# A change to a kernel

A Trainium2 kernel in raw Bass. Each change is traced through the code before it is run; then its result is given, and at the end why.

## The inputs

From the reference program:

~~~python
kernel_name = 'mk_audio_tower_d1_tok_aud1d256_r4_f6013a'
~~~

The reference program's inputs, by name, type and shape:

~~~text
x: float32 [16, 4000]
L0_attn_Wq: float32 [64, 512]
L0_attn_Wk: float32 [64, 512]
L0_attn_Wv: float32 [64, 512]
L0_attn_Wo: float32 [512, 64]
L0_ffn_sW1: float32 [64, 64]
L0_ffn_sb1: float32 [64]
L0_ffn_sW2: float32 [64, 128]
L0_ffn_sb2: float32 [128]
L0_ffn_sW3: float32 [128, 64]
L0_ffn_sb3: float32 [64]
L0_ffn_eW1: float32 [4, 64, 128]
L0_ffn_eb1: float32 [4, 128]
L0_ffn_eW2: float32 [4, 128, 64]
L0_ffn_eb2: float32 [4, 64]
L0_ffn_eW3: float32 [4, 64, 64]
L0_ffn_eb3: float32 [4, 64]
L0_ffn_gW: float32 [64, 4]
L0_ffn_gb: float32 [4]
~~~

## The kernel

This version passes the check below. Parts that the changes do not touch are left out, as marked.

~~~python
from contextlib import ExitStack
import numpy as np
import concourse.bass as bass
from concourse import mybir
ALU = mybir.AluOpType
ACT = mybir.ActivationFunctionType
F32 = mybir.dt.float32
F16 = mybir.dt.float16
I32 = mybir.dt.int32
AX_X = mybir.AxisListType.X
NB, NS = 16, 4000
UP, WIN = 4, 64
HOP = WIN // UP
NW = (UP * (NS - 1) + 1 - WIN) // WIN + 1
P = (NW + 1) // 2
TAP = 2 * HOP + 3
TAPS = 36
NBIN = WIN // 2 + 1
F, H, E = WIN, 8, 4
R = F // 2
NG = NB // 2
TB = 2 * P
TG = 2 * TB
QSCALE = 64.0
SCORE_SCALE = float(F) ** 0.5 / QSCALE
# ... lines 26 to 31 stand in the diff
    for name, n in sizes:
# ... lines 33 to 39 stand in the diff
                   ("b1", E + 1), ("b2", 3), ("gb", E), ("b3", 2 * F)])
NV = 4 * E + 2
KV = 72
def constants():
    a = -0.75
    cf = np.zeros((128, NCF), np.float32)
    for c in range(2):
        for i in range(HOP):
            for j in range(UP):
                for k in range(4):
# ... lines 50 to 58 stand in the diff
            cf[c * WIN + n, at + NBIN + k - 1] = 0.5 * np.sin(2 * np.pi * n * k / WIN)
    for r in range(4):
        at = CF["fold4"][0] + r * R
        for k in range(R):
            cf[k, at + k] += 1
            cf[R, at + k] -= 2 if k else 1
            if k:
                cf[F - k, at + k] += 1
    for c in range(2):
        for v in range(2, 4):
            cf[c * NV + v * E:c * NV + v * E + E, CF["minus_low"][0]] = -1
        cf[c * NV + 4 * E + 1, CF["minus_low"][0]] = -1
    ch = np.zeros((128, NCH), np.float16)
    ch[:, slice(*CH["ident"])] = np.eye(128)
    for pair in range(2):
        for c in range(2):
            for v in range(2):
                for e in range(2):
                    at = CH["spread"][0] + (2 * pair + c) * 128 + e * F
                    ch[c * NV + v * E + 2 * pair + e, at:at + F] = 1
    return cf, ch
def build(nc, x, cf_in, ch_in, wa_in, wf_in, out, y_dram):
    with ExitStack() as ctx:
        def sb(name, shape, dt=F32):
            return ctx.enter_context(nc.sbuf_tensor(name, shape, dt))
        def sem(name):
            return ctx.enter_context(nc.semaphore(name))
        cf = sb("cf", [128, NCF])
        ch = sb("ch", [128, NCH], F16)
        wa = sb("wa", [F, NWA])
        wf = sb("wf", [128, NWF])
        area = sb("area", [128, 3 * NB * P + 2 * NB * F])
        tapsT = area[:, 0:NB * P]
        poly = area[:, NB * P:2 * NB * P]
        gauss = area[:, 2 * NB * P:3 * NB * P]
        spec2 = area[0:P, 3 * NB * P:].rearrange("p (t f) -> p t f", f=F)
        H1 = area[:, 0:2 * (E + 1) * TG].rearrange("p (s e n) -> p s e n", s=2, e=E + 1)
        H2 = area[:, 2 * (E + 1) * TG:2 * (E + 4) * TG].rearrange("p (s k n) -> p s k n", s=2, k=3)
        square7 = sb("square7", [128, NB * P])
        mag = sb("mag", [P, NB * 2, NBIN + 1])
        masked = sb("masked", [P, NB * 2, NBIN])
        dist = sb("dist", [P, NB * 2, NBIN])
        tok = sb("tok", [P, NB * 2, F])
        norm = sb("norm", [P, 8, NB * 2])
        xn = sb("xn", [P, NB * 2, R])
# ... lines 104 to 110 stand in the diff
        scoreW = sb("scoreW", [128, H, 2, R], F16)
        scoreP = sb("scoreP", [128, 2, 4, R], F16)
        outW = sb("outW", [128, 2, F])
        XT = sb("XT", [128, 3, TG], F16)
        YP = sb("YP", [128, 2, 2, 2, TG], F16)
        YS = sb("YS", [128, 3, H, TG], F16)
        probs = sb("probs", [P, 3, 4, TB])
        ZS = sb("ZS", [128, 2, 2, TG])
        h2 = sb("h2", [P, NB * 2, F])
# ... lines 120 to 124 left out
        X2T = sb("X2T", [128, NG, TG], F16)
# ... lines 126 to 130 left out
        gt = sb("gt", [P, 5, NB, E])
        gs = sb("gs", [P, 8, NB])
        w16 = sb("w16", [P, NB, KV], F16)
        WT = sb("WT", [KV, NB, P], F16)
        H2r = sb("H2r", [128, 2, 2, TG])
        res = sb("res", [P, 2, 2, 2, F])
        ps = ctx.enter_context(nc.psum_tensor("ps", [128, 8, 512], F32))
        def half_bank(n, rows, tiles):
            return ps[0:rows, n, :].bitcast(F16)[:, 0:tiles * 128].rearrange("p (t n) -> p t n", t=tiles)
        ident16 = ch[:, slice(*CH["ident"])]
        interp_in, const_in, const16_in, attn_w_in, ffn_w_in = (
# ... lines 142 to 149 stand in the diff
                             "wout_mm", "wout_cp"))
        xn_pool = sem("xn_pool")
        xs0_done, xs_pool, half_set, square_done, rstd_done = (
            sem(s) for s in ("xs0_done", "xs_pool", "half_set", "square_done", "rstd_done"))
        xt_mm, xt_cp, y_mm, y_hi, y_lo = (sem(s) for s in ("xt_mm", "xt_cp", "y_mm", "y_hi", "y_lo"))
        y_out = [[sem(f"y_out{i}_{k}") for k in range(2)] for i in range(2)]
        y_in = [[sem(f"y_in{i}_{k}") for k in range(2)] for i in range(3)]
        yd_mm, yd_hi, yd_lo = (sem(s) for s in ("yd_mm", "yd_hi", "yd_lo"))
        s_mm, s_act, z_mm, z_cp = (sem(s) for s in ("s_mm", "s_act", "z_mm", "z_cp"))
        ao_mm, h2_done = (sem(s) for s in ("ao_mm", "h2_done"))
        mirrored, packed = sem("mirrored"), sem("packed")
        ln_dve, ln_pool, x2s_done, x2t_mm, x2t_cp = (sem(s) for s in ("ln_dve", "ln_pool", "x2s_done", "x2t_mm", "x2t_cp"))
        w1_split, gate_mm, gate_dve, gate_act, b3_hi = (
            sem(s) for s in ("w1_split", "gate_mm", "gate_dve", "gate_act", "b3_hi"))
        route_done, wt_mm, wt_cp = (sem(s) for s in ("route_done", "wt_mm", "wt_cp"))
        l1_mm, l1_act, l1_dve, l2_mm, l2_act = (sem(s) for s in ("l1_mm", "l1_act", "l1_dve", "l2_mm", "l2_act"))
        wb_mm, mix_done, l3_mm, res_done = (
            sem(s) for s in ("wb_mm", "mix_done", "l3_mm", "res_done"))
        out_done = [sem("out_done0"), sem("out_done1")]
# ... lines 169 to 174 stand in the diff
        def stage_read(eng, g, k):
            eng.wait_ge(y_in[g % 3][k], 64 * ((g - 1) // 3 + 1))
# ... lines 177 to 187 stand in the diff
                    stage_read(sp, g - 3, k)
                sp.wait_ge(y_lo, 2 * g + k - 1)
                sp.dma_start(y_dram[g % 3][:, :, k, :], YP[:, g % 2, :, k, :]).then_inc(y_out[g % 2][k], 16)
            def read_back(g, k):
                sp.wait_ge(y_out[g % 2][k], 16 * ((g + 1) // 2))
                if g >= 3:
                    sp.wait_ge(s_mm, 8 * (g - 3) + 4 * (k + 1))
                stage = y_dram[g % 3]
                for hl in range(2):
                    for copy in range(2):
                        row = 64 * hl + R * copy
                        src = bass.AP(stage.tensor, stage.offset + (2 * hl + k) * TG,
                                      [[4 * TG, R], [R * 4 * TG, 4], [1, TG]])
                        sp.dma_start(YS[row:row + R, g % 3, 4 * k:4 * k + 4, :], src).then_inc(y_in[g % 3][k], 16)
# ... lines 202 to 206 left out
            for g in range(NG):
                sp.wait_ge(res_done, g + 1)
                sp.dma_start(out[2 * g:2 * g + 2, 0:NW - 1, :].rearrange("b (p c) f -> p b (c f)", c=2),
                             res[0:P - 1, g % 2].rearrange("p b c f -> p b (c f)")).then_inc(out_done[g % 2], 16)
                sp.dma_start(out[2 * g:2 * g + 2, NW - 1, :].rearrange("(a b) f -> a b f", a=1),
                             res[P - 1:P, g % 2, :, 0, :]).then_inc(out_done[g % 2], 16)
            for k in range(2):
                sp.wait_ge(out_done[k], 32 * (NG // 2))
        @block.tensor
        def _(pe):
            mm = nc.tensor.matmul
            def keep_warm(count):
                for _ in range(count):
# ... lines 220 to 256 stand in the diff
                       wqT[k0:k0 + F, h // 2, :], wkT[k0:k0 + F, h // 2, :].unsqueeze(1).broadcast_to([F, 2, R]),
                       start=True, stop=True)
            t.then_inc(wprod_mm, 1)
            keep_warm(6)
            pe.wait_ge(wv_cp, 1)
            for h in range(H):
                at = R * (h % 4)
                t = mm(ps[at:at + R, 2, (h // 4) * F:(h // 4 + 1) * F], wvT[:, h, :],
                       wa[:, WA["o"][0] + h * F:WA["o"][0] + (h + 1) * F], start=True, stop=True)
            t.then_inc(wout_mm, 1)
            keep_warm(6)
            def x_transpose(g):
                if g == 0:
                    pe.wait_ge(xs0_done, 1)
                    pe.wait_ge(const16_in, 16)
# ... lines 272 to 281 left out
                xt = half_bank(7 if g else 1, 128, 4)
                for i in range(4):
                    for c in range(4):
                        t = nc.tensor.transpose(xt[R * c:R * c + R, i, 0:P], xs[:, 4 * g + i, R * (c % 2):R * (c % 2) + R],
                                                ident16[0:P, 0:P])
                t.then_inc(xt_mm, 1)
            def y_project(g, k):
                pe.wait_ge(xt_cp, g + 1)
                if g == 1:
                    pe.wait_ge(packed, 2)
                else:
                    pe.wait_ge(y_lo, 2 if g == 2 else 2 * g + k - 2)
                for i in range(4):
                    last = mm(ps[R * i:R * i + R, y_bank(g, k), 0:TG], scoreP[:, k, i, :], XT[:, g % 3, :],
                              start=True, stop=True)
                last.then_inc(y_mm, 1)
            def y_pair(p):
                if p == 0:
                    pe.wait_ge(xt_cp, 1)
                    pe.wait_ge(wprod_lo, 1)
                    pe.wait_ge(wout_cp, 1)
                slot = 4 * (p % 2) + 2 * (p // 2)
                mm(ps[:, PAIR_BANK[p], 0:TG], scoreW[:, slot:slot + 2].rearrange("p h r f -> p (h r f)"), XT[:, 0, :],
                   start=True, stop=True).then_inc(yd_mm, 1)
            def scores(n):
                g, t = divmod(n, 8)
                (bb, half), cj = unit_of[t // 2], t % 2
                if g >= 1 and cj == 0 and bb == 0:
                    stage_read(pe, g, half)
                if n >= 2:
                    pe.wait_ge(s_act, n - 1)
                if g == 0:
# ... lines 314 to 320 stand in the diff
                                          XT[F * j:F * j + F, 0, key:key + P],
                                          YS[F * j:F * j + F, 0, 2 * pair + hl, bb * TB:(bb + 1) * TB],
                                          start=(hl == 0), stop=(hl == 1))
                    last.then_inc(s_mm, 1)
                    return
                for j in range(2):
                    for c in range(4):
                        k0, k1 = R * c, min(R * c + R, P)
                        last = mm(ps[k0:k1, 2 * (n % 2) + j, 0:TG].rearrange("p (h n) -> p h n", h=2),
                                  XT[:, g % 3, (2 * bb + cj) * P + k0:(2 * bb + cj) * P + k1],
                                  YS[:, g % 3, 4 * half + 2 * j:4 * half + 2 * j + 2, bb * TB:(bb + 1) * TB],
                                  start=True, stop=True)
                last.then_inc(s_mm, 1)
            def mix(n):
                g, t = divmod(n, 8)
                u, cj = t // 2, t % 2
                bb, half = unit_of[u]
                keys = P - cj
                pe.wait_ge(s_act, n + 1)
# ... lines 340 to 348 stand in the diff
                              start=(cj == 0), stop=(cj == 1))
                last.then_inc(z_mm, 1)
            def attn_out(g):
                pe.wait_ge(z_cp, 4 * g + 4)
                for t in range(4):
                    for half in range(2):
                        for c in range(4):
                            q0, q1 = R * c, min(R * c + R, P)
                            last = mm(ps[q0:q1, 7, t * F:(t + 1) * F], ZS[:, g % 2, half, t * P + q0:t * P + q1],
                                      outW[:, half, :], start=(half == 0), stop=(half == 1))
                last.then_inc(ao_mm, 1)
            def x2_transpose(g):
# ... lines 361 to 365 left out
                for i in range(4):
                    for c in range(4):
                        last = nc.tensor.transpose(xt[R * c:R * c + R, i, 0:P], x2s[:, g % 2, i, R * c:R * c + R],
                                                   ident16[0:P, 0:P])
                last.then_inc(x2t_mm, 1)
            def gates(r):
                bank = 6 + r
# ... lines 373 to 376 left out
                for i in range(NB):
                    row = NB * r + i
                    last = mm(ps[0:P, bank, 2 * i * E:2 * (i + 1) * E],
                              X2T[:, row // 4, (row % 4) * P:(row % 4 + 1) * P],
                              wg[:].rearrange("p k e -> p (k e)"), start=True, stop=True)
                last.then_inc(gate_mm, 1)
            def routing_T(r):
                pe.wait_ge(route_done, r + 1)
                pe.wait_ge(w16_set, 1)
                wt = half_bank(6 + r, KV, 8)
                for b in range(8):
                    last = nc.tensor.transpose(wt[:, b, 0:P], w16[:, 8 * r + b, :], ident16[0:P, 0:P])
                last.then_inc(wt_mm, 1)
            x_transpose(0)
            for p in range(4):
                y_pair(p)
            x_transpose(1)
            for n in range(8 * NG):
                g, t = divmod(n, 8)
# ... lines 396 to 403 stand in the diff
                    y_project(2, n - 7)
                if t == (3 if g == 1 else 1) and 1 <= g < NG - 2:
                    x_transpose(g + 2)
                if t == (4 if g == 1 else 2) and 1 <= g < NG - 2:
                    y_project(g + 2, 0)
                if t == (5 if g == 1 else 4) and 1 <= g < NG - 2:
                    y_project(g + 2, 1)
# ... lines 411 to 422 left out
            def layer1(g, e):
# ... lines 424 to 430 left out
                for k, w in enumerate((w1h, w1l)):
                    for c in range(2):
                        if e < E:
                            last = mm(ps[F * c:F * c + F, n % 3, 0:TG], w[:, e * 128 + F * c:e * 128 + F * c + F],
                                      X2T[:, g, :], start=(k == 0), stop=(k == 1))
                        else:
                            last = mm(ps[F * c:F * c + F, n % 3, 0:TB].rearrange("p (b n) -> p b n", b=2),
# ... lines 438 to 441 left out
            def layer2(g, k):
                if g >= 1 and k == 0:
                    pe.wait_ge(l2_act, 3 * g)
                if k < 2:
# ... lines 446 to 448 left out
                    for j in range(2):
                        e = 2 * k + j
                        last = mm(ps[F * j:F * j + F, 3 + k, 0:TG],
                                  wf[:, WF["w2"][0] + e * F:WF["w2"][0] + (e + 1) * F], H1[:, g % 2, e, :],
                                  start=True, stop=True)
                else:
                    pe.wait_ge(l2_act, 3 * g + 2)
                    pe.wait_ge(l1_dve, 2 * g + 2)
                    for m in range(2):
                        for c in range(2):
                            at = WF["w2s"][0] + F * m
                            last = mm(ps[F * m:F * m + F, 3 + c, 0:TB], wf[F * c:F * c + F, at:at + F],
                                      H1[F * c:F * c + F, g % 2, E, 0:TB], start=True, stop=True)
                last.then_inc(l2_mm, 1)
            def spread(g, k):
# ... lines 464 to 468 left out
                for c in range(2):
                    for e in range(2):
                        at = CH["spread"][0] + (2 * k + c) * 128 + F * e
                        o = ps[F * e:F * e + F, 5, 0:TG].rearrange("p (b c n) -> p b c n", b=2, c=2)[:, :, c, :]
                        last = mm(o, ch[0:KV, at:at + F], WT[:, 2 * g:2 * g + 2, :], start=True, stop=True)
                last.then_inc(wb_mm, 1)
            def layer3(g):
# ... lines 476 to 479 left out
                for t in range(4):
                    b, c = divmod(t, 2)
                    for q0, q1 in ((0, F), (F, P)):
                        mm(ps[q0:q1, OUT_BANK[g], t * F:(t + 1) * F], WT[:, 2 * g + b, q0:q1], b3s[:, c * F:(c + 1) * F],
                           start=True, stop=False)
                    for k in range(3):
                        for q0, q1 in ((0, F), (F, P)):
                            last = mm(ps[q0:q1, OUT_BANK[g], t * F:(t + 1) * F],
# ... lines 488 to 533 left out
        def parts(rows):
            return xs[:, rows, 0:R], xs[:, rows, R:2 * R], xn[:, rows, :]
        dve1_at = {}
        gate_at = {}
        class Steps:
            def __init__(self, eng, s):
                self.eng, self.s, self.n = eng, s, 0
            def done(self, ins):
                ins.then_inc(self.s, 1)
                self.n += 1
                return self.n
            def wait(self, n=None):
                self.eng.wait_ge(self.s, self.n if n is None else n)
# ... lines 547 to 563 stand in the diff
            def peaks(rows):
                return mag[:, rows, NBIN:NBIN + 1].broadcast_to([P, rows.stop - rows.start, NBIN])
            def power(rows, q):
                dve.wait_ge(sq_done, q)
                dve1_at["power", rows.start] = st.done(
                    v.tensor_tensor(spec2[:, rows, 1:NBIN - 1], spec2[:, rows, 1:NBIN - 1],
                                    spec2[:, rows, NBIN:F], ALU.add))
            def over(rows):
                dve1_at["over", rows.start] = st.done(
                    v.scalar_tensor_tensor(masked[:, rows, :], peaks(rows), -ALPHA, mag[:, rows, 0:NBIN],
                                           ALU.mult, ALU.add))
            def distance(rows):
                st.wait(st.done(v.tensor_tensor(masked[:, rows, :], masked[:, rows, :], mag[:, rows, 0:NBIN], ALU.mult)))
                dve1_at["dist", rows.start] = st.done(
                    v.scalar_tensor_tensor(dist[:, rows, :], peaks(rows), -BETA, masked[:, rows, :],
                                           ALU.mult, ALU.add))
            power(first, 1)
            st.wait()
            dve1_at["peak"] = st.done(
                v.tensor_reduce(spec2[:, first, NBIN], spec2[:, first, 0:NBIN], AX_X, ALU.max))
            power(second, 2)
            power(rest, 4)
# ... lines 586 to 592 stand in the diff
            dve.wait_ge(act1, 3)
            distance(first)
            dve.wait_ge(act1, 4)
            distance(others)
            def soft_minimum(rows):
                st.wait()
                dve1_at["token", rows.start] = st.done(
                    v.tensor_tensor(tok[:, rows, 0:NBIN], masked[:, rows, :], dist[:, rows, :], ALU.subtract))
            def total(rows, of):
                st.wait()
                st.done(v.tensor_tensor(norm[:, 1, rows], of[:, rows, 0], of[:, rows, R], ALU.add))
                st.wait(st.done(v.tensor_reduce(norm[:, 0, rows], of[:, rows, 0:NBIN], AX_X, ALU.add)))
                st.done(v.scalar_tensor_tensor(norm[:, 2, rows], norm[:, 0, rows], 2.0, norm[:, 1, rows],
                                               ALU.mult, ALU.subtract))
            def centre(rows):
                st.wait()
                dve1_at["centred", rows.start] = st.done(
                    v.scalar_tensor_tensor(mag[:, rows, 0:NBIN], wide(2, rows, NBIN, norm), -1.0 / F,
                                           tok[:, rows, 0:NBIN], ALU.mult, ALU.add))
# ... lines 612 to 614 left out
            def variance(rows):
                st.wait()
                dve1_at["variance", rows.start] = st.done(
                    v.tensor_scalar(norm[:, 3, rows], norm[:, 2, rows], 1.0 / F, EPS, ALU.mult, ALU.add))
# ... lines 619 to 626 left out
            low = scoreW[F:128].rearrange("p (i s) r f -> p i (s r f)", i=2)
# ... lines 628 to 631 left out
            rows = slice(0, 4)
            dve.wait_ge(rstd_done, 1)
            st.wait(st.done(v.tensor_tensor(xn[:, rows, :], mag[:, rows, 0:R], wide(4, rows, R, norm), ALU.mult)))
# ... lines 635 to 637 left out
            def x_take(g):
                dve.wait_ge(xt_mm, g + 1)
                if g >= 3:
                    dve.wait_ge(s_mm, 8 * (g - 2))
                v.tensor_copy(XT[:, g % 3, :].rearrange("p (t n) -> p t n", t=4),
                              half_bank(7 if g else 1, 128, 4)[:, :, 0:P]).then_inc(xt_cp, 1)
            def y_take(g, k):
# ... lines 645 to 648 left out
                if g >= 2:
                    v.tensor_copy(YP[:, g % 2, 0, k, :], ps[:, y_bank(g, k), 0:TG]).then_inc(y_hi, 1)
                dve.wait_ge(y_hi, m + 1)
                v.tensor_tensor(YP[:, g % 2, 1, k, :], ps[:, y_bank(g, k), 0:TG], YP[:, g % 2, 0, k, :],
                                ALU.subtract).then_inc(y_lo, 1)
            def z_take(g, u):
                bb, half = unit_of[u]
# ... lines 656 to 658 left out
                v.tensor_copy(ZS[:, g % 2, half, bb * TB:(bb + 1) * TB],
                              ps[:, 4 + bb, half * TB:(half + 1) * TB]).then_inc(z_cp, 1)
            def add_attention(g):
                rows = slice(4 * g, 4 * g + 4)
                dve.wait_ge(ao_mm, g + 1)
                dve.wait_ge(mirrored, 2)
                v.scalar_tensor_tensor(h2[:, rows, :], ps[0:P, 7, 0:4 * F].rearrange("p (t f) -> p t f", f=F), 0.0,
                                       tok[:, rows, :], ALU.max, ALU.add).then_inc(h2_done, 1)
            def centre2(g):
                rows = slice(4 * g, 4 * g + 4)
                dve.wait_ge(h2_done, g + 1)
                v.tensor_reduce(lnst[:, 0, :], h2[:, rows, :], AX_X, ALU.add).then_inc(ln_dve, 1)
# ... lines 671 to 673 left out
                v.scalar_tensor_tensor(ln[:], lnst[:, 0, :].unsqueeze(2).broadcast_to([P, 4, F]), -1.0 / F,
                                       h2[:, rows, :], ALU.mult, ALU.add).then_inc(ln_dve, 1)
            def squares2(g):
                dve.wait_ge(ln_pool, 5 * g + 1)
                v.tensor_reduce(lnst[:, 2, :], lnsq[:], AX_X, ALU.add).then_inc(ln_dve, 1)
# ... lines 679 to 685 left out
            def per_token(row):
                return gs[:, row].unsqueeze(2).broadcast_to([P, NB, E])
            def gate_logits(r):
# ... lines 689 to 691 left out
                gb = wf[0:P, slice(*WF["gb"])].unsqueeze(1).broadcast_to([P, NB, E])
                step(v.tensor_reduce(gt[:, 0], ps[0:P, 6 + r, 0:2 * NB * E].rearrange("p (t k e) -> p t e k", k=2, e=E),
                                     AX_X, ALU.add))
                step(v.tensor_tensor(gt[:, 0], gt[:, 0], gb, ALU.add))
# ... lines 696 to 698 left out
            def gate_softmax(r):
# ... lines 700 to 702 left out
                gst.done(v.tensor_reduce(gs[:, 1], gt[:, 1], AX_X, ALU.add))
# ... lines 704 to 707 left out
            def count_wins(d):
                gst.wait()
                gst.done(v.tensor_tensor(gt[:, 0, :, 0:E - d], gt[:, 0, :, 0:E - d], gt[:, 1 + d, :, 0:E - d], ALU.add))
# ... lines 711 to 722 left out
            def gate_gap(r):
# ... lines 724 to 728 left out
                gst.done(v.tensor_reduce(gs[:, 4], gt[:, 4], AX_X, ALU.add))
                gate_at["gap", r] = gst.n
            def gate_rows(r):
# ... lines 732 to 734 left out
                step(v.tensor_tensor(gt[:, 0], gt[:, 2], gt[:, 3], ALU.add))
                wv = w16[:, 8 * r:8 * r + 8, 0:2 * NV].rearrange("p b (c v) -> p b c v", c=2)
                weight = gt[:, 0].rearrange("p (b c) e -> p b c e", c=2)
                for k in (0, 2 * E):
                    gst.done(v.tensor_copy(wv[:, :, :, k:k + E], weight))
                step(v.memset(wv[:, :, :, 4 * E:NV], 1.0))
                gst.done(v.tensor_tensor(wv[:, :, :, E:2 * E], weight, wv[:, :, :, 0:E], ALU.subtract))
                v.tensor_tensor(wv[:, :, :, 3 * E:4 * E], weight, wv[:, :, :, 0:E], ALU.subtract).then_inc(route_done, 1)
# ... lines 743 to 760 stand in the diff
            variance(third)
            y_take(1, 1)
            z_take(0, 0)
            soft_minimum(later)
            total(later, tok)
            z_take(0, 1)
            centre(later)
            x_take(2)
# ... lines 769 to 776 left out
            x_take(3)
# ... lines 778 to 783 left out
            for g in range(2, NG):
                z_take(g - 1, 3)
                if g + 2 < NG:
                    x_take(g + 2)
# ... lines 788 to 813 left out
            def relu1(g, e):
# ... lines 815 to 818 left out
                wide1 = TG if e < E else TB
                v.tensor_scalar(H1[:, g % 2, e, 0:wide1], ps[:, n % 3, 0:wide1],
                                wf[:, WF["b1"][0] + e:WF["b1"][0] + e + 1],
                                0.0, ALU.add, ALU.max).then_inc(l1_dve, 1)
            def weigh(g, k):
# ... lines 824 to 827 left out
                v.tensor_tensor(H2[:, g % 2, k, :], H2r[:, g % 2, k, :], ps[:, 5, 0:TG], ALU.mult).then_inc(mix_done, 1)
            def finish(g):
# ... lines 830 to 832 left out
                v.tensor_tensor(res[:, g % 2].rearrange("p b c f -> p (b c) f"),
                                ps[0:P, OUT_BANK[g], 0:4 * F].rearrange("p (t f) -> p t f", f=F),
                                h2[:, 4 * g:4 * g + 4, :], ALU.add).then_inc(res_done, 1)
# ... lines 836 to 868 left out
                    relu1(g + 1, 4)
                if g == 2:
                    gate_wins_far(1)
                if g == 3:
                    routing_take(1)
        @block.scalar
        def _(act):
# ... lines 876 to 899 stand in the diff
            fn(mag[:, others, 0:NBIN], spec2[:, others, 0:NBIN], ACT.Sqrt).then_inc(act1, 1)
            def mask(rows):
                act.wait_ge(dve1, dve1_at["over", rows.start])
                fn(masked[:, rows, :], masked[:, rows, :], ACT.Sigmoid).then_inc(act1, 1)
            def distance_plus(rows):
                act.wait_ge(dve1, dve1_at["dist", rows.start])
# ... lines 906 to 912 stand in the diff
            act.wait_ge(vfold_mm, 1)
            fn(wvT[:].rearrange("p h n -> p (h n)"), ps[0:F, 3, 0:H * R], ACT.Copy).then_inc(wv_cp, 1)
# ... lines 915 to 931 stand in the diff
                fn(gt[:, 2], gt[:, 0], ACT.Sigmoid, scale=-1.0).then_inc(gate_act, 1)
            def gap_sigmoids(r):
                act.wait_ge(gate_dve, gate_at["gap", r])
                fn(gs[:, 5], gs[:, 4], ACT.Sigmoid).then_inc(gate_act, 1)
                fn(gs[:, 6], gs[:, 4], ACT.Sigmoid, scale=-1.0).then_inc(gate_act, 1)
            for n in range(8 * NG):
                act.wait_ge(s_mm, n + 1)
                if n >= 3:
# ... lines 940 to 947 stand in the diff
                if n == 8 * (NG - 2) + 4:
                    gate_sigmoids(0)
                if n == 8 * (NG - 1) + 7:
                    gap_sigmoids(0)
            def relu1(g, e):
                n = (E + 1) * g + e
                act.wait_ge(l1_mm, n + 1)
                if g >= 2:
                    act.wait_ge(l2_mm, 3 * (g - 1))
                fn(H1[:, g % 2, e, :], ps[:, n % 3, 0:TG], ACT.Relu,
                   bias=wf[:, WF["b1"][0] + e:WF["b1"][0] + e + 1]).then_inc(l1_act, 1)
            def relu2(g, k):
# ... lines 960 to 963 left out
                if k < 2:
                    dst, src = H2r[:, g % 2, k, :], ps[:, 3 + k, 0:TG]
                else:
                    dst = H2[:, g % 2, 2, :].rearrange("p (b c n) -> p c b n", b=2, c=2)
                    src = ps[:, 3:5, 0:TB].rearrange("p c (b n) -> p c b n", b=2)
                fn(dst, src, ACT.Relu,
                   bias=wf[:, WF["b2"][0] + k:WF["b2"][0] + k + 1]).then_inc(l2_act, 1)
# ... lines 971 to 976 left out
                        relu1(g + 1, k)
                    if g == 1 and k == 2:
                        gate_sigmoids(1)
                    if g == 3 and k == 1:
                        gap_sigmoids(1)
        @block.gpsimd
# ... lines 983 to 992 stand in the diff
                v.tensor_tensor(norm[:, 4, rows], norm[:, 3, rows], half_neg[0:P, rows],
                                ALU.pow).then_inc(rstd_done, 1)
            def split_rows(g):
                rows = slice(4 * g, 4 * g + 4)
                pool.wait_ge(rstd_done, min(g + 1, 5))
                v.tensor_tensor(xn[:, rows, :], mag[:, rows, 0:R],
                                norm[:, 4, rows].unsqueeze(2).broadcast_to([P, 4, R]), ALU.mult).then_inc(xn_pool, 1)
# ... lines 1000 to 1004 left out
            def norm2(g):
# ... lines 1006 to 1008 left out
                v.tensor_scalar(lnst[:, 3, :], lnst[:, 2, :], 1.0 / F, EPS, ALU.mult, ALU.add).then_inc(ln_pool, 1)
# ... lines 1010 to 1021 left out
            inverse_deviation(slice(0, 4), first)
            inverse_deviation(slice(4, 8), first)
            split_rows(1)
            pool.wait_ge(wprod_lo, 1)
            for k in range(2):
                v.tensor_copy(scoreP[:, k].rearrange("p (j i) r -> p i j r", i=2),
                              scoreW[:, :, 0, :].rearrange("p (i a j) r -> p i a j r", i=2, a=2)[:, :, k]).then_inc(packed, 1)
# ... lines 1029 to 1032 left out
            b3 = wf[0:KV, slice(*WF["b3"])]
            v.tensor_copy(b3h[:], b3).then_inc(b3_hi, 1)
            pool.wait_ge(b3_hi, 1)
            v.tensor_scalar(b3h[:], b3h[:], cf[0:KV, slice(*CF["minus_low"])], None, ALU.mult).then_inc(b3_hi, 1)
            pool.wait_ge(b3_hi, 2)
            v.tensor_tensor(b3s[:], b3h[:], b3, ALU.add).then_inc(w1_split, 1)
# ... lines 1039 to 1042 left out
            inverse_deviation(slice(8, 12), third)
            split_rows(2)
            inverse_deviation(slice(12, 16), third)
            split_rows(3)
            inverse_deviation(later, later)
            for rows in (slice(0, 16), later):
# ... lines 1049 to 1057 left out
def kernel(**inputs):
# ... lines 1059 to 1063 left out
    wo = a["L0_attn_Wo"].reshape(F, H * F)
    by_head = [a["L0_attn_W" + c].reshape(F, F, H).transpose(0, 2, 1).reshape(F, H * F) for c in "qkv"]
    wa = np.concatenate([*by_head, wo], axis=1)
    wf = np.zeros((128, NWF), f32)
    def put(name, at, rows, block):
        c0 = WF[name][0] + at
        wf[rows:rows + block.shape[0], c0:c0 + block.shape[1]] = block
    for half in range(2):
        for e in range(E):
            put("w1", e * 128, half * F, ffn["eW1"][e])
        put("w1", E * 128, half * F, ffn["sW1"])
        put("gate", 0, half * F, ffn["gW"])
# ... lines 1076 to 1083 left out
    for c in range(2):
        put("b1", E, c * F, ffn["sb1"][:, None])
    put("b2", 2, 0, ffn["sb2"][:, None])
    put("gb", 0, 0, np.broadcast_to(ffn["gb"][None, :], (128, E)))
    last_bias = stacked((ffn["eb3"], 4), (ffn["sb3"][None, :], 2))
    for c in range(2):
        put("b3", c * F, c * NV, last_bias)
# ... lines 1091 to 1096 stand in the diff
              "wa_in": np.ascontiguousarray(wa), "wf_in": wf}
    nc = bacc.Bacc("TRN2", target_bir_lowering=False, num_devices=1)
    aps = [nc.dram_tensor(n, v.shape, mybir.dt.from_np(v.dtype), kind="ExternalInput").ap() for n, v in arrays.items()]
    out = nc.dram_tensor("tower_out", (NB, NW, F), F32, kind="ExternalOutput").ap()
    y_stage = [nc.dram_tensor(f"y_stage{i}", (128, 2, 2, TG), F16, kind="Internal").ap() for i in range(3)]
    build(nc, *aps, out, y_stage)
    r = run_bass_kernel_spmd(nc, [arrays], core_ids=[0])
    return r.results[0]["tower_out"]
~~~

## The check

Each version is built for the chip and then run in the instruction-level simulator with its race detector on. The run must end, and the outputs must be finite and agree with the reference within bounds. A version can fail by a data race, a semaphore race, a deadlock, NaN or inf, wrong values, a read of memory that it has not written, or a refusal by the build. The simulator fills memory that was never written with NaN and refuses most reads of bytes that still belong to an earlier tile. The race detector takes semaphore waits and drains, with what follows from them, as order. Queue order serves between TensorE's matmuls and transposes, except in the row-tile case below; on another engine it does not order a compute instruction's write after an earlier compute instruction's read, whatever the distance. It also counts as data races, when nothing orders them, two engines on one PSUM bank and 32-partition quadrant, reads included; two matmuls from different row tiles of one tiling mode into one bank and quadrant; and two Pool instructions in which different Q7 cores both read or both write the same 16 partitions, the cores being counted from each operand's start partition. A wait on an engine's compute instruction covers its earlier compute instructions. Most reads of SBUF or PSUM bytes last written under another tensor's name are refused, padding included.

## Change 1, to the kernel above

~~~diff
--- before.py
+++ after.py
@@ -26,6 +26,7 @@
 ALPHA, BETA = 0.12, 0.9
 PAIR_BANK = (2, 3, 4, 5)
 EPS = 1e-5
+OFFSET = 0.3
 OUT_BANK = (NG - 1) * (6,) + (7,)
 def columns(sizes):
     at, out = 0, {}
@@ -33,7 +34,7 @@
         out[name] = (at, at + n)
         at += n
     return out, at
-CF, NCF = columns([("interp", 128), ("dft", 128), ("fold4", 128), ("minus_low", 1)])
+CF, NCF = columns([("interp", 128), ("dft", F), ("fold4", 128), ("minus_low", 1)])
 CH, NCH = columns([("ident", 128), ("spread", 4 * 128)])
 WA, NWA = columns([("q", H * F), ("k", H * F), ("v", H * F), ("o", H * F)])
 WF, NWF = columns([("w1", E * 128 + F), ("gate", E), ("w2", E * F), ("w2s", 128), ("w3", 3 * F),
@@ -50,9 +51,10 @@
                     t = abs(j / UP - (k - 1))
                     w = ((a + 2) * t - (a + 3)) * t * t + 1 if t <= 1 else ((a * t - 5 * a) * t + 8 * a) * t - 4 * a
                     cf[c * HOP + i + k, CF["interp"][0] + c * WIN + UP * i + j] += w
+    cf[TAP, slice(*CF["interp"])] = OFFSET
     n = np.arange(WIN)
     for c in range(2):
-        at = CF["dft"][0] + c * WIN
+        at = CF["dft"][0]
         for k in range(NBIN):
             cf[c * WIN + n, at + k] = 0.5 * np.cos(2 * np.pi * n * k / WIN)
         for k in range(1, NBIN - 1):
@@ -104,7 +106,7 @@
         xs = sb("xs", [P, NB * 2, 2 * R], F16)
         half_neg = sb("half_neg", [128, 2 * NB])
         warm = sb("warm", [128, 128], F16)
-        idle = sb("idle", [1, 3])
+        idle = sb("idle", [1, 2])
         wqT = sb("wqT", [128, H // 2, 128])
         wkT = sb("wkT", [128, H // 2, R])
         wvT = sb("wvT", [F, H, R])
@@ -142,8 +144,8 @@
             sem(s) for s in ("interp_in", "const_in", "const16_in", "attn_w_in", "ffn_w_in"))
         taps_in = [sem(f"taps_in{q}") for q in range(2)]
         w16_set = sem("w16_set")
-        warm_set, idle_set, pad_set, pad_pool, interp_mm, gsq_done, gauss_done, poly_done, sum_done = (
-            sem(s) for s in ("warm_set", "idle_set", "pad_set", "pad_pool", "interp_mm", "gsq_done", "gauss_done", "poly_done", "sum_done"))
+        warm_set, idle_set, pad_set, pad_pool, interp_mm, gsq_done, gauss_done, poly_done, sum_done, sum_pool = (
+            sem(s) for s in ("warm_set", "idle_set", "pad_set", "pad_pool", "interp_mm", "gsq_done", "gauss_done", "poly_done", "sum_done", "sum_pool"))
         dft_mm, sq_done, act1, dve1 = (sem(s) for s in ("dft_mm", "sq_done", "act1", "dve1"))
         wfold_mm, vfold_mm, wq_cp, wk_cp, wv_cp, wprod_mm, wprod_hi, wprod_lo, wout_mm, wout_cp = (
             sem(s) for s in ("wfold_mm", "vfold_mm", "wq_cp", "wk_cp", "wv_cp", "wprod_mm", "wprod_hi", "wprod_lo",
@@ -169,6 +171,7 @@
         block = ctx.enter_context(nc.Block())
         first, others, third, later = slice(0, 8), slice(8, 2 * NB), slice(8, 16), slice(16, 2 * NB)
         second, rest = slice(8, 16), slice(16, 2 * NB)
+        batch0, batch1, both = slice(0, TB), slice(TB, TG), slice(0, TG)
         unit_of = [(bb, half) for half in range(2) for bb in range(2)]
         def y_bank(g, k):
             return 7 if k == 1 and g in (1, 2) else 6
@@ -177,11 +180,12 @@
         @block.sync
         def _(sp):
             for i, cols in enumerate((slice(0, 4 * P), slice(4 * P, NB * P))):
-                sp.wait_ge(pad_set, i + 1)
                 if i:
+                    sp.wait_ge(pad_set, 1)
                     sp.wait_ge(pad_pool, 1)
                 sp.dma_start(tapsT[0:TAPS, cols], x[:, cols]).then_inc(taps_in[i], 16)
             sp.dma_start(wa[:], wa_in).then_inc(attn_w_in, 16)
+            sp.dma_start(ch[:], ch_in).then_inc(const16_in, 16)
             sp.dma_start(wf[:], wf_in).then_inc(ffn_w_in, 16)
             def send(g, k):
                 if g >= 4:
@@ -220,37 +224,47 @@
                     mm(ps[:, 0, :].rearrange("p (a n) -> p a n", a=4), warm[:],
                        warm[:].unsqueeze(1).broadcast_to([128, 4, 128]), start=True, stop=True)
             pe.wait_ge(warm_set, 1)
-            keep_warm(8)
+            keep_warm(6)
             pe.wait_ge(interp_in, 16)
             for q in range(4):
                 if q < 2:
                     pe.wait_ge(taps_in[q], 16)
-                mm(ps[:, 4 + q, 0:4 * P], cf[:, slice(*CF["interp"])], tapsT[:, 4 * q * P:4 * (q + 1) * P],
+                rows = TAPS if q == 0 else 128
+                mm(ps[:, 4 + q, 0:4 * P], cf[0:rows, slice(*CF["interp"])], tapsT[0:rows, 4 * q * P:4 * (q + 1) * P],
                    start=True, stop=True).then_inc(interp_mm, 1)
             pe.wait_ge(const_in, 16)
             for q in range(4):
-                pe.wait_ge(sum_done, q + 1)
+                if q < 3:
+                    pe.wait_ge(sum_pool, q + 1)
+                else:
+                    pe.wait_ge(sum_done, 1)
+                if q >= 2:
+                    pe.wait_ge(poly_done, 2 * q - 2)
                 for i in range(4):
                     b = 4 * q + i
-                    t = mm(ps[0:P, q, i * 128:(i + 1) * 128], poly[:, b * P:(b + 1) * P], cf[:, slice(*CF["dft"])],
-                           start=True, stop=True)
+                    for c in range(2):
+                        k0 = WIN * c
+                        t = mm(ps[0:P, 2 * q + c, i * F:(i + 1) * F], poly[k0:k0 + WIN, b * P:(b + 1) * P],
+                               cf[k0:k0 + WIN, slice(*CF["dft"])], start=True, stop=True)
                 t.then_inc(dft_mm, 1)
             pe.wait_ge(attn_w_in, 16)
             fold4 = cf[0:F, slice(*CF["fold4"])]
+            pe.wait_ge(sq_done, 1)
             for p in range(H // 2):
-                mm(ps[:, 4, p * 128:(p + 1) * 128], wa[:, WA["q"][0] + p * 128:WA["q"][0] + (p + 1) * 128], fold4,
+                mm(ps[:, 0, p * 128:(p + 1) * 128], wa[:, WA["q"][0] + p * 128:WA["q"][0] + (p + 1) * 128], fold4,
                    start=True, stop=True)
             for p in range(H // 2):
-                t = mm(ps[:, 5, p * R:(p + 1) * R], wa[:, WA["k"][0] + p * 128:WA["k"][0] + (p + 1) * 128],
+                t = mm(ps[:, 1, p * R:(p + 1) * R], wa[:, WA["k"][0] + p * 128:WA["k"][0] + (p + 1) * 128],
                        fold4[:, 0:R], start=True, stop=True)
             t.then_inc(wfold_mm, 1)
-            pe.wait_ge(sq_done, 4)
+            pe.wait_ge(sq_done, 2)
             for h in range(H):
                 t = mm(ps[0:F, 3, h * R:(h + 1) * R], wa[:, WA["v"][0] + h * F:WA["v"][0] + (h + 1) * F],
                        fold4[:, 0:R], start=True, stop=True)
             t.then_inc(vfold_mm, 1)
             pe.wait_ge(wq_cp, 1)
             pe.wait_ge(wk_cp, 1)
+            pe.wait_ge(sq_done, 4)
             for h in range(H):
                 k0 = F * (h % 2)
                 t = mm(ps[:, 6 + h % 2, (h // 2) * F:(h // 2 + 1) * F].rearrange("p (r f) -> p r f", r=2),
@@ -314,7 +328,7 @@
                     key = (2 * bb + cj) * P
                     for i in range(2):
                         pair = 2 * half + i
-                        pe.wait_ge(yd_lo, pair + 1)
+                        pe.wait_ge(yd_lo, 5 + i if half else 4 if n >= 1 else 1 + i)
                         for hl in range(2):
                             for j in range(2):
                                 last = mm(ps[0:P, 2 * (n % 2) + j, i * TB:(i + 1) * TB],
@@ -340,9 +354,9 @@
                 if cj == 0 and 4 * g + u >= 2:
                     pe.wait_ge(z_cp, 4 * g + u - 1)
                 if n == 0:
-                    pe.wait_ge(yd_lo, 3)
+                    pe.wait_ge(yd_lo, 5)
                 if n == 2:
-                    pe.wait_ge(yd_lo, 4)
+                    pe.wait_ge(yd_lo, 6)
                 for hh in range(4):
                     last = mm(ps[R * hh:R * hh + R, 4 + bb, half * TB:(half + 1) * TB],
                               xn[0:keys, 4 * g + 2 * bb + cj, :], probs[0:keys, n % 3, hh, :],
@@ -396,8 +410,9 @@
                 scores(n)
                 if n >= 2:
                     mix(n - 2)
-                if n in (0, 1):
-                    y_project(1, n)
+                if n == 1:
+                    y_project(1, 0)
+                    y_project(1, 1)
                 if n == 6:
                     x_transpose(2)
                 if n in (7, 8):
@@ -547,17 +562,15 @@
         @block.vector
         def _(dve):
             v = nc.vector
-            for cols in (slice(0, 4 * P), slice(4 * P, 8 * P)):
-                v.memset(tapsT[:, cols], 0.0).then_inc(pad_set, 1)
+            v.memset(tapsT[:, 4 * P:10 * P], 0.0).then_inc(pad_set, 1)
             for q in range(4):
                 cols = slice(4 * q * P, 4 * (q + 1) * P)
                 dve.wait_ge(gsq_done, q + 1)
                 v.scalar_tensor_tensor(poly[:, cols], ps[:, 4 + q, 0:4 * P], 4.0, square7[:, cols],
                                        ALU.mult, ALU.add).then_inc(poly_done, 1)
-                dve.wait_ge(poly_done, q + 1)
-                dve.wait_ge(gauss_done, q + 1)
-                v.scalar_tensor_tensor(poly[:, cols], poly[:, cols], 1.2, gauss[:, cols],
-                                       ALU.add, ALU.add).then_inc(sum_done, 1)
+            dve.wait_ge(poly_done, 4)
+            dve.wait_ge(gauss_done, 4)
+            v.tensor_tensor(poly[:, 12 * P:], poly[:, 12 * P:], gauss[:, 12 * P:], ALU.add).then_inc(sum_done, 1)
             st = Steps(dve, dve1)
             def wide(row, rows, n, of):
                 return of[:, row, rows].unsqueeze(2).broadcast_to([P, rows.stop - rows.start, n])
@@ -586,7 +599,7 @@
             dve.wait_ge(act1, 1)
             over(first)
             dve.wait_ge(wfold_mm, 1)
-            v.tensor_copy(wqT[:].rearrange("p a n -> p (a n)"), ps[:, 4, :]).then_inc(wq_cp, 1)
+            v.tensor_copy(wqT[:].rearrange("p a n -> p (a n)"), ps[:, 0, :]).then_inc(wq_cp, 1)
             dve.wait_ge(act1, 2)
             st.wait(st.done(v.tensor_reduce(mag[:, others, NBIN], mag[:, others, 0:NBIN], AX_X, ALU.max)))
             over(others)
@@ -743,18 +756,20 @@
             def routing_take(r):
                 dve.wait_ge(wt_mm, r + 1)
                 v.tensor_copy(WT[:, 8 * r:8 * r + 8, :], half_bank(6 + r, KV, 8)[:, :, 0:P]).then_inc(wt_cp, 1)
-            def pair_low(p):
-                dve.wait_ge(yd_hi, p + 1)
-                v.tensor_tensor(YS[:, 0, 2 * p + 1, :], ps[:, PAIR_BANK[p], 0:TG], YS[:, 0, 2 * p, :],
+            def pair_low(i, p, cols):
+                dve.wait_ge(yd_hi, i + 1)
+                v.tensor_tensor(YS[:, 0, 2 * p + 1, cols], ps[:, PAIR_BANK[p], cols], YS[:, 0, 2 * p, cols],
                                 ALU.subtract).then_inc(yd_lo, 1)
             x_take(0)
             total(third, tok)
+            pair_low(0, 0, batch0)
+            pair_low(1, 1, batch0)
+            pair_low(2, 0, batch1)
+            pair_low(3, 1, batch1)
+            x_take(1)
+            pair_low(4, 2, both)
             centre(third)
-            pair_low(0)
-            pair_low(1)
-            x_take(1)
-            pair_low(2)
-            pair_low(3)
+            pair_low(5, 3, both)
             square(third)
             y_take(1, 0)
             total(third, masked)
@@ -876,24 +891,20 @@
             n_interp = CF["interp"][1]
             act.dma_start(cf[:, 0:n_interp], cf_in[:, 0:n_interp]).then_inc(interp_in, 16)
             act.dma_start(cf[:, n_interp:], cf_in[:, n_interp:]).then_inc(const_in, 16)
-            act.dma_start(ch[:], ch_in).then_inc(const16_in, 16)
             fn = nc.scalar.activation
             for q in range(4):
                 cols = slice(4 * q * P, 4 * (q + 1) * P)
                 act.wait_ge(interp_mm, q + 1)
-                fn(square7[:, cols], ps[:, 4 + q, 0:4 * P], ACT.Square, bias=-0.7).then_inc(gsq_done, 1)
+                fn(square7[:, cols], ps[:, 4 + q, 0:4 * P], ACT.Square, bias=-0.7 - OFFSET).then_inc(gsq_done, 1)
                 act.wait_ge(gsq_done, q + 1)
                 fn(gauss[:, cols], square7[:, cols], ACT.Exp, scale=-0.5).then_inc(gauss_done, 1)
             def spectrum_square(q):
                 act.wait_ge(dft_mm, q + 1)
-                fn(spec2[:, 8 * q:8 * q + 8, :], ps[0:P, q, :].rearrange("p (t f) -> p t f", f=F),
+                fn(spec2[:, 8 * q:8 * q + 8, :].rearrange("p (b c) f -> p b c f", c=2),
+                   ps[0:P, 2 * q:2 * q + 2, 0:4 * F].rearrange("p c (b f) -> p b c f", f=F),
                    ACT.Square).then_inc(sq_done, 1)
-            spectrum_square(0)
-            spectrum_square(1)
-            act.wait_ge(idle_set, 1)
-            fn(idle[:, 1:2], idle[:, 0:1], ACT.Sqrt)
-            spectrum_square(2)
-            spectrum_square(3)
+            for q in range(4):
+                spectrum_square(q)
             act.wait_ge(dve1, dve1_at["peak"])
             fn(mag[:, first, :], spec2[:, first, 0:NBIN + 1], ACT.Sqrt).then_inc(act1, 1)
             act.wait_ge(dve1, dve1_at["power", rest.start])
@@ -906,7 +917,7 @@
                 fn(dist[:, rows, :], dist[:, rows, :], ACT.Softplus).then_inc(act1, 1)
             mask(first)
             act.wait_ge(wfold_mm, 1)
-            fn(wkT[:].rearrange("p a n -> p (a n)"), ps[:, 5, 0:H // 2 * R], ACT.Copy).then_inc(wk_cp, 1)
+            fn(wkT[:].rearrange("p a n -> p (a n)"), ps[:, 1, 0:H // 2 * R], ACT.Copy).then_inc(wk_cp, 1)
             mask(others)
             distance_plus(first)
             distance_plus(others)
@@ -915,17 +926,20 @@
             act.wait_ge(wprod_mm, 1)
             fn(scoreW[:].rearrange("p (i s) r f -> p i (s r f)", i=2), ps[:, 6:8, 0:4 * F],
                ACT.Copy, scale=QSCALE).then_inc(wprod_hi, 1)
-            fn(idle[:, 2:3], idle[:, 0:1], ACT.Sigmoid)
+            act.wait_ge(idle_set, 1)
+            fn(idle[:, 1:2], idle[:, 0:1], ACT.Sigmoid)
             act.wait_ge(wout_mm, 1)
             fn(outW[:].rearrange("p a f -> p (a f)"), ps[:, 2, 0:2 * F], ACT.Copy).then_inc(wout_cp, 1)
             def second_high(k):
                 act.wait_ge(y_mm, k + 1)
                 fn(YP[:, 1, 0, k, :], ps[:, y_bank(1, k), 0:TG], ACT.Copy).then_inc(y_hi, 1)
-            def pair_high(p):
+            def pair_high(p, cols):
                 act.wait_ge(yd_mm, p + 1)
-                fn(YS[:, 0, 2 * p, :], ps[:, PAIR_BANK[p], 0:TG], ACT.Copy).then_inc(yd_hi, 1)
-            for p in range(4):
-                pair_high(p)
+                fn(YS[:, 0, 2 * p, cols], ps[:, PAIR_BANK[p], cols], ACT.Copy).then_inc(yd_hi, 1)
+            for cols in (batch0, batch1):
+                for p in range(2):
+                    pair_high(p, cols)
+            pair_high(2, both)
             def gate_sigmoids(r):
                 act.wait_ge(gate_dve, gate_at["logits", r])
                 fn(gt[:, 1], gt[:, 0], ACT.Sigmoid).then_inc(gate_act, 1)
@@ -940,8 +954,10 @@
                     act.wait_ge(z_mm, n - 2)
                 fn(probs[:, n % 3].rearrange("p (j h) n -> p j (h n)", j=2), ps[0:P, 2 * (n % 2):2 * (n % 2) + 2, 0:TG],
                    ACT.Sigmoid, scale=SCORE_SCALE).then_inc(s_act, 1)
-                if n in (0, 1):
-                    second_high(n)
+                if n == 0:
+                    pair_high(3, both)
+                if n in (1, 2):
+                    second_high(n - 1)
                 if n == 6:
                     act.wait_ge(dve1, dve1_at["centred", later.start])
                     fn(masked[:, later, :], mag[:, later, 0:NBIN], ACT.Square).then_inc(square_done, 1)
@@ -983,10 +999,15 @@
         def _(pool):
             v = nc.gpsimd
             v.memset(warm[:], 0.0).then_inc(warm_set, 1)
-            v.memset(tapsT[:, 8 * P:NB * P], 0.0).then_inc(pad_pool, 1)
+            v.memset(tapsT[:, 10 * P:NB * P], 0.0).then_inc(pad_pool, 1)
             v.memset(half_neg[:], -0.5).then_inc(half_set, 1)
             v.memset(idle[:], 0.0).then_inc(idle_set, 1)
             v.memset(w16[:, :, 2 * NV:KV], 0.0).then_inc(w16_set, 1)
+            for q in range(3):
+                cols = slice(4 * q * P, 4 * (q + 1) * P)
+                pool.wait_ge(poly_done, q + 1)
+                pool.wait_ge(gauss_done, q + 1)
+                v.tensor_tensor(poly[:, cols], poly[:, cols], gauss[:, cols], ALU.add).then_inc(sum_pool, 1)
             pool.wait_ge(half_set, 1)
             def inverse_deviation(rows, of):
                 pool.wait_ge(dve1, dve1_at["variance", of.start])
@@ -1091,6 +1112,7 @@
     cf, ch = constants()
     padded = np.pad(a["x"], ((0, 0), (1, 2 * HOP)), mode="edge")
     taps = np.zeros((TAPS, NB, P), f32)
+    taps[TAP] = 1.0
     for s in range(TAP):
         taps[s] = padded[:, s:s + 2 * HOP * P:2 * HOP]
     arrays = {"x_in": taps.reshape(TAPS, NB * P), "cf_in": cf, "ch_in": ch,
~~~

### Trace

1. Hunks in order.
 - `OFFSET = 0.3`; the `dft` block shrinks from 128 to 64 columns; row 35 of `interp` holds 0.3; both dft chunks share columns.
 - `idle` shrinks to [1, 2]; semaphore `sum_pool` and slices `batch0`, `batch1`, `both` are new.
 - Sync: the first taps DMA no longer waits; the second waits `pad_set` 1 and `pad_pool` 1; the `ch` load moves here from the ACT queue.
 - PE: `keep_warm(6)`; interp q=0 takes 36 rows; the dft becomes two 64-row products into banks 2q and 2q+1; folds move to banks 0 and 1 with new `sq_done` waits.
 - PE: new `yd_lo` thresholds in `scores` and `mix`; both `y_project(1, ·)` run at n=1.
 - DVE: one pad memset; poly without the 1.2; one sum for q=3; `wqT` copied from bank 0; six `pair_low` calls.
 - ACT: bias -1.0; spectrum read across two banks; the Sqrt on `idle` dropped and the `idle_set` wait moved; `pair_high` split by batch; pair 3 after n=0.
 - Pool: the pad is 10P to 16P; three in-place sums on `poly`.
 - Host: `taps[35] = 1.0`.

2. Sizes and arithmetic. NW = 249, P = 125, TB = 250, TG = 500, TAP = 35. The interp index `c*HOP + i + k` reaches 16+15+3 = 34, so row 35 is free. The product becomes y+0.3. Bias -1.0 gives (y-0.7)^2, and 4(y+0.3) = 4y+1.2 replaces the removed 1.2. The value is unchanged.

3. Is any tap byte unwritten? For q=0 the operand is `tapsT[0:36, 0:500]`, all of it loaded by the first DMA. For q=1 to 3 all 128 rows are read. DVE zeroes columns 500:1250 and Pool 1250:2000, and the second DMA waits for both before writing rows 0:36. PE waits `taps_in[1]` at q=1, which covers the memsets. This closes.

4. Pool sums. `pool.wait_ge(poly_done, q + 1)` and `pool.wait_ge(gauss_done, q + 1)` cover both inputs, which lie in SBUF and start at partition 0. PE waits `sum_pool` q+1 for q<3. For q=3, DVE waits `poly_done` 4 and `gauss_done` 4, then increments `sum_done`. No cycle appears: Pool needs DVE and ACT, and neither needs Pool at that point.

5. The dft banks. For q=0, c=0 goes to bank 0 from rows 0:64 and c=1 to bank 1 from rows 64:128. Do different row tiles share a bank? Within one q they never do. For q=2, banks 4 and 5 were read by ACT and DVE for interp 0 and 1; `poly_done` 2 covers both readers, since each poly waited for `gsq_done`. For q=3, `poly_done` 4 covers banks 6 and 7.

6. The spectrum read takes `ps[0:P, 2q:2q+2, 0:256]` as (b, c, f) and writes token 8q+2b+c, which matches batch b and chunk c. It waits for `dft_mm` q+1, whose increment is on the last product. Columns 0:33 are cosines and 33:64 sines in either chunk. This closes.

7. Folds. The k fold writes bank 1 from row tile 0, after dft q=0 c=1 wrote it from row tile 1. `pe.wait_ge(sq_done, 1)` orders them through the ACT read. The v fold in bank 3 waits `sq_done` 2, and wprod in banks 6 and 7 waits `sq_done` 4. The `keep_warm(6)` after wprod overwrites bank 0, but `wq_cp` was waited for by then. `x_transpose(0)` into bank 1 follows the `wk_cp` wait.

8. `idle`: the wait on `idle_set` moves with its first remaining use, and columns 0 and 1 fit. `ch` still increments `const16_in` by 16, and PE waits for it in `x_transpose(0)`.

9. Pair counts. ACT issues (0,b0), (1,b0), (0,b1), (1,b1), (2,both), then (3,both) after the n=0 sigmoid, so `yd_hi` runs 1 to 6 in that order. DVE's `pair_low` i=0 to 5 uses the same pairs and columns and waits for `yd_hi` i+1. Every subtraction finds its high half written.

10. Scores and mix. n=0 reads batch 0 of pairs 0 and 1 and waits `yd_lo` 1 and 2; it writes banks 0 and 1. n=1 writes banks 2 and 3, whose readers are finished at `yd_lo` 4. n=2 takes batch 1, also covered by 4. n=4 waits 5 and 6. mix(0) enters bank 4 after `yd_lo` 5, and mix(2) enters bank 5 after 6. PE is ordered against both readers.

11. Are the two readers of one pair bank ordered against each other? ACT runs `for cols in (batch0, batch1): for p in range(2): pair_high(p, cols)`, and its only wait is `act.wait_ge(yd_mm, p + 1)`. PAIR_BANK[0] is bank 2.
 - ACT's first read takes bank 2, columns 0:250, and sets `yd_hi` to 1.
 - DVE's `pair_low(0, 0, batch0)` waits `yd_hi` 1, then reads bank 2, columns 0:250.
 - ACT's third read, `pair_high(0, batch1)`, takes bank 2, columns 250:500.
 Both use partitions 0:128, so all four quadrants coincide.

12. Could another wait order DVE's read before ACT's third? ACT waits only on `yd_mm` here, which PE raises; `y_pair` for p=0 waits `xt_cp`, `wprod_lo` and `wout_cp`, all before `pair_low(0)`. No ACT wait mentions `yd_lo`, and the next ACT wait outside pairs is `s_mm` 1, after all five reads. The opposite order is absent too, since DVE waits only for `yd_hi` 1 where the third read raises it to 3. The pair is unordered.

13. Do disjoint columns excuse it? The Trainium skill's PSUM page says that ScalarE and VectorE reading one bank and quadrant at once collide even at disjoint columns, and that reads against reads are included. The check also counts it. In the kernel before, ACT read each bank once and DVE only after it, so no such overlap existed. Bank 3 repeats the fault: `pair_high(1, batch1)` against `pair_low(1, 1, batch0)`. Pairs 2 and 3 use `both` and have one ACT read each, so they are ordered.

14. Remaining places. Both `y_project(1, ·)` calls wait `xt_cp` 2 and `packed` 2; bank 7 was freed by `x_take(1)`. `second_high` follows at n=1 and 2 on `y_mm` 1 and 2. DVE's `pair_low(5)` needs `yd_hi` 6, which needs only scores(0) and its sigmoid, and scores(0) needs only `yd_lo` 2. No cycle is seen.

15. Weighing. Arithmetic, initialisation, row tiles and counts close. The split of pairs 0 and 1 by batch makes ACT return to banks 2 and 3 while DVE reads them, with no semaphore between the two. That pair is unordered on every schedule, so the forecast is a PSUM bank conflict reported as a data race, first on bank 2.

Verdict before the run: it fails with a data race (chance of passing: 5 in 100).

### Result

The version failed with a data race.

~~~text
PsumBankConflict: PSUM bank conflict (core 0): DVE READ(ps) and the earlier Activation READ(ps) both use PSUM bank 2, partitions 0-31, and nothing orders them: the earlier instruction is Activation instruction #28 and engine DVE is only synchronized with Activation instructions through #26.
Prior Instruction I-3334 : ACT Activation wait:S[yd_mm]>=1 out=[dt.float16@YS_set+250:[[12000, 128], [1, 250]]] in=[dt.float32@ps_set+1274:[[4096, 128], [1, 250]], 0, 1, 0] func=ActivationFunctionType.Copy  update:S[yd_hi]++1
Current Instruction I-2725 : DVE TensorTensor wait:S[yd_hi]>=1 out=[dt.float16@YS_set+500:[[12000, 128], [1, 250]]] in=[dt.float32@ps_set+1024:[[4096, 128], [1, 250]], dt.float16@YS_set:[[12000, 128], [1, 250]]] op=AluOpType.subtract  update:S[yd_lo]++1
Prior Instruction Traceback:
  File 
~~~

## Trying a fix

Steps 11 to 13 found it: Activation #28, I-3334, reads `ps_set+1274`, bank 2's batch 1, while DVE's I-2725 reads `ps_set+1024`, knowing Activation only through #26. The repair must hold each batch 1 `pair_high` until that bank's first `pair_low`; bank 3 needs it too.

~~~diff
--- before.py
+++ after.py
@@ -939,4 +939,6 @@
             for cols in (batch0, batch1):
                 for p in range(2):
+                    if cols == batch1:
+                        act.wait_ge(yd_lo, p + 1)
                     pair_high(p, cols)
             pair_high(2, both)
~~~

`yd_lo` 1 and 2 put ACT's second visits to banks 2 and 3 behind DVE's first ones; DVE's second visits already wait for `yd_hi` 3 and 4. The new risk is a cycle, but `pair_low(0, 0, batch0)` and `pair_low(1, 1, batch0)` need only `yd_hi` 1 and 2, raised before the new waits. DVE alone raises `yd_lo`. A second fault that the first one hid, perhaps near left-out lines, is the larger doubt. Chance of passing: 87 in 100.

The patched version passed the check.

The pass confirms that the two waits order the reads in banks 2 and 3; the patched version was not run on a chip. It cures the fault and keeps the batch split. It gives up the overlap of ACT's batch 1 copy with DVE's batch 0 subtraction in each bank, and it also holds the ACT instructions that follow in the queue, such as `pair_high(2, both)`. "need only `yd_hi` 1 and 2" is too narrow: `x_take(0)` and `total(third, tok)` stand earlier in DVE's queue, with their own waits. "The repair must hold" is too strong: waits for `yd_hi` 3 and 4 in front of DVE's two batch 0 subtractions would order the same reads the other way round; that was not run.

## Why change 1 failed

The rule, from the check and the Trainium skill's PSUM page, is that two engines on one bank and quadrant need an order, reads and disjoint columns included. Before the change, ACT read each pair's bank once, and DVE read it only after `yd_hi` had counted that read.

On a chip, the page reports `PSUM_COLLISION` and mostly wrong read data when such reads overlap; this kernel was not run there.

The trace in hindsight. Steps 11 and 12 decided it: they name the pair of reads and show that no wait orders them either way. The result agrees with step 13 that disjoint columns do not excuse two reads. Step 13's second conflict, on bank 3, is not named by the message, but the printed waits show it; the patched version orders it with `yd_lo` 2. No run tested that wait alone. Step 14's "needs only" is too narrow: `pair_high(3, both)` also waits for `yd_mm` 4, and `x_transpose(1)` stands before `scores(0)` in PE's queue; its conclusion stands, since the patched version ran without a deadlock. The patched version leaves the dft, fold, pad and Pool changes as they were and passes in the simulator, so they did not cause this failure.

To carry over. When two engines access one PSUM bank and 32-partition quadrant in several pieces, check every access of the one against every access of the other, reads and disjoint columns included: a semaphore for piece one does not by itself order piece two.
